# Replacing SimpleNamespace with a plain attribute-holder class for the kernel's sizes, DRAM tensors, SBUF tensors, and general-path buffers and semaphores

A Trainium2 kernel in raw Bass, reviewed for correctness before it was run.

## The reference

~~~python
import numpy as np
import jax
import jax.numpy as jnp
def _softmax(x, axis=-1):
    return jax.nn.softmax(x, axis=axis)
def _gelu(x):
    return jax.nn.gelu(x, approximate=True)
def _silu(x):
    return jax.nn.silu(x)
def _sigmoid(x):
    return jax.nn.sigmoid(x)
def _layernorm(x, axis=-1, eps=1e-05):
    m = jnp.mean(x, axis=axis, keepdims=True)
    v = jnp.var(x, axis=axis, keepdims=True)
    return (x - m) / jnp.sqrt(v + eps)
def _scatter_add(tgt, idx, src, axis=0):
    return tgt.at[idx].add(src)
def _segment_sum(src, seg, n):
    return jax.ops.segment_sum(src, seg, n)
kernel_name = 'mk_gnn_preln_d2_gnn_r8_153af7'
def setup_inputs(seed: int=0):
    np.random.seed(seed)
    _w = jnp.asarray
    def _rec_inputs():
        import jax
        import jax.numpy as jnp
        _gk = jax.random.key(seed)
        x = -0.000202 + 1 * jax.random.normal(jax.random.fold_in(_gk, 1), (6250, 64), jnp.float32)
        src = jax.random.randint(jax.random.fold_in(_gk, 2), (200000,), 0, 6250, jnp.int32)
        dst = jax.random.randint(jax.random.fold_in(_gk, 3), (200000,), 0, 6250, jnp.int32)
        _o = jnp.argsort(dst, stable=True)
        src = src[_o]
        dst = dst[_o]
        edge_type_8 = jax.random.randint(jax.random.fold_in(_gk, 12), (200000,), 0, 8, jnp.int32)
        return (x, src, dst, edge_type_8)
    x, src, dst, edge_type_8 = _rec_inputs()
    def _L0_gnn_setup():
        import jax, jax.numpy as jnp
        import numpy as np
        N_NODES = 12500
        N_EDGES = 200000
        D = 64
        def _ngcf_conv(x, W1, W2, src, dst, n_nodes):
            ones = jnp.ones(src.shape[0], dtype=x.dtype)
            deg_out = jnp.clip(jax.ops.segment_sum(ones, src, num_segments=n_nodes), 1.0)
            deg_in = jnp.clip(jax.ops.segment_sum(ones, dst, num_segments=n_nodes), 1.0)
            norm = jax.lax.rsqrt(deg_out[src] * deg_in[dst])
            h_src = x[src]
            h_dst = x[dst]
            msg = (h_src @ W1 + h_src * h_dst @ W2) * norm[:, None]
            agg = jax.ops.segment_sum(msg, dst, num_segments=n_nodes)
            return x @ W1 + agg
        key = jax.random.key(seed)
        ks = jax.random.split(key, 8)
        s = 1.0 / np.sqrt(D)
        return {'x': jax.random.normal(ks[0], (N_NODES, D), dtype=jnp.float32), 'edge_src': jax.random.randint(ks[1], (N_EDGES,), 0, N_NODES, dtype=jnp.int32), 'edge_dst': jax.random.randint(ks[2], (N_EDGES,), 0, N_NODES, dtype=jnp.int32), 'W1_1': jax.random.normal(ks[3], (D, D), dtype=jnp.float32) * s, 'W2_1': jax.random.normal(ks[4], (D, D), dtype=jnp.float32) * s, 'W1_2': jax.random.normal(ks[5], (D, D), dtype=jnp.float32) * s, 'W2_2': jax.random.normal(ks[6], (D, D), dtype=jnp.float32) * s}
    _L0_gnn_all = _L0_gnn_setup()
    _L0_gnn_in = {k: v for k, v in _L0_gnn_all.items() if k in ('W1_1', 'W2_1', 'W1_2', 'W2_2')}
    del _L0_gnn_all
    def _L1_gnn_setup():
        import jax, jax.numpy as jnp
        import numpy as np
        N_NODES = 6250
        N_EDGES = 100000
        FEAT_DIM = 64
        NUM_RELS = 8
        key = jax.random.key(seed)
        k1, k2, k3, k4, k5 = jax.random.split(key, 5)
        features = jax.random.normal(k1, (N_NODES, FEAT_DIM), dtype=jnp.float32)
        limit = np.sqrt(2.0) * np.sqrt(6.0 / (FEAT_DIM + FEAT_DIM))
        weight_r = jax.random.uniform(k2, (NUM_RELS, FEAT_DIM, FEAT_DIM), dtype=jnp.float32, minval=-limit, maxval=limit)
        src = jax.random.randint(k3, (N_EDGES,), 0, N_NODES, dtype=jnp.int64 if jax.config.jax_enable_x64 else jnp.int32)
        dst = jax.random.randint(k4, (N_EDGES,), 0, N_NODES, dtype=src.dtype)
        etype = jax.random.randint(k5, (N_EDGES,), 0, NUM_RELS, dtype=src.dtype)
        return {'features': features, 'weight_r': weight_r, 'src': src, 'dst': dst, 'etype': etype}
    _L1_gnn_all = _L1_gnn_setup()
    _L1_gnn_in = {k: v for k, v in _L1_gnn_all.items() if k in ('weight_r',)}
    del _L1_gnn_all
    return {'x': x, 'src': src, 'dst': dst, 'edge_type_8': edge_type_8, 'L0_gnn_W1_1': _L0_gnn_in['W1_1'], 'L0_gnn_W2_1': _L0_gnn_in['W2_1'], 'L0_gnn_W1_2': _L0_gnn_in['W1_2'], 'L0_gnn_W2_2': _L0_gnn_in['W2_2'], 'L1_gnn_weight_r': _L1_gnn_in['weight_r']}
def reference(x, src, dst, edge_type_8, L0_gnn_W1_1, L0_gnn_W2_1, L0_gnn_W1_2, L0_gnn_W2_2, L1_gnn_weight_r):
    import jax
    import jax.numpy as jnp
    def _L0_gnn_ref(x, edge_src, edge_dst, W1_1, W2_1, W1_2, W2_2):
        import jax, jax.numpy as jnp
        import numpy as np
        N_NODES = 12500
        N_EDGES = 200000
        D = 64
        def _ngcf_conv(x, W1, W2, src, dst, n_nodes):
            ones = jnp.ones(src.shape[0], dtype=x.dtype)
            deg_out = jnp.clip(jax.ops.segment_sum(ones, src, num_segments=n_nodes), 1.0)
            deg_in = jnp.clip(jax.ops.segment_sum(ones, dst, num_segments=n_nodes), 1.0)
            norm = jax.lax.rsqrt(deg_out[src] * deg_in[dst])
            h_src = x[src]
            h_dst = x[dst]
            msg = (h_src @ W1 + h_src * h_dst @ W2) * norm[:, None]
            agg = jax.ops.segment_sum(msg, dst, num_segments=n_nodes)
            return x @ W1 + agg
        n = x.shape[0]
        h = _ngcf_conv(x, W1_1, W2_1, edge_src, edge_dst, n)
        h = jax.nn.relu(h)
        h = _ngcf_conv(h, W1_2, W2_2, edge_src, edge_dst, n)
        return h
    def _L1_gnn_ref(features, weight_r, src, dst, etype):
        import jax, jax.numpy as jnp
        import numpy as np
        N_NODES = 6250
        N_EDGES = 100000
        FEAT_DIM = 64
        NUM_RELS = 8
        N, D = features.shape
        c = 0.2
        deg = jax.ops.segment_sum(jnp.ones(dst.shape, dtype=features.dtype), dst, num_segments=N)
        hw = jnp.einsum('nd,rdf->rnf', features, weight_r)
        msg = hw[etype, src] / deg[dst][:, None]
        M = jax.ops.segment_sum(msg, dst, num_segments=N)
        updated = jax.nn.relu(c * features + (1.0 - c) * M)
        return jnp.where((deg > 0)[:, None], updated, features)
    h = jnp.maximum(_layernorm(x, axis=-1), 0.0)
    x = x + _L0_gnn_ref(h, src, dst, L0_gnn_W1_1, L0_gnn_W2_1, L0_gnn_W1_2, L0_gnn_W2_2)
    h = jnp.maximum(_layernorm(x, axis=-1), 0.0)
    x = x + _L1_gnn_ref(h, L1_gnn_weight_r, src, dst, edge_type_8)
    return x
_drawn_inputs = setup_inputs
def setup_inputs(seed=0):
    import zlib
    import numpy as np
    out = dict(_drawn_inputs(seed))
    spreads = {}
    factors = {}
    for name, (base, spread) in spreads.items():
        noise = np.random.default_rng([zlib.crc32(name.encode()), seed]).standard_normal(out[name].shape)
        drawn = base * np.exp(spread * noise) if base else spread * noise
        out[name] = jnp.asarray(drawn.astype(out[name].dtype))
    for name, factor in factors.items():
        out[name] = (out[name] * factor).astype(out[name].dtype)
    return out
~~~

## The kernel before

This version passed the check below.

Parts that the change does not touch are left out, as marked.

~~~python
from contextlib import ExitStack
from types import SimpleNamespace
import concourse.bass as bass
from concourse import mybir
P = 128
F32 = mybir.dt.float32
BF16 = mybir.dt.bfloat16
F16 = mybir.dt.float16
I32 = mybir.dt.int32
U32 = mybir.dt.uint32
ALU = mybir.AluOpType
ACT = mybir.ActivationFunctionType
X = mybir.AxisListType.X
EPS = 1e-5
BANK = 512
GROUP = 8
ROW = 32
GROUP_TILES = 3
PIECES = 3
WIN = 128
MARGIN = 62
def sizes(N, E, D, R):
    z = SimpleNamespace(N=N, E=E, D=D, R=R)
    z.NB = -(-N // P)
    z.NP = z.NB * P
    z.DEG = z.NP // z.NB and E // N
    z.TILES = -(-E // (P * ROW)) * ROW
    z.EP = z.TILES * P
    z.QT = 14
    z.Q = z.TILES // z.QT
    z.QE = z.QT * P
    z.ROWS = z.EP // ROW
    z.TROWS = -(-(z.ROWS + 4 * GROUP_TILES) // 16) * 16
    z.SCR = ROW * (z.TROWS - 1) + P
    z.GB = P // GROUP
    z.CT = z.GB * GROUP_TILES
    z.KEYS = GROUP * z.NB
    z.STEP = 4
    z.SEG = -(-N // BANK)
    z.FLAG_GROUPS = -(-N // GROUP)
    assert z.Q * z.QT == z.TILES and z.TILES * z.STEP == z.NP and z.KEYS <= BANK
    assert z.Q <= P and z.NB <= P and E > (z.Q - 1) * z.QE
    return z
class Steps:
    def __init__(self, eng, sem):
        self.eng, self.sem, self.n = eng, sem, 0
    def did(self, instruction):
        self.n += 1
        instruction.then_inc(self.sem, 1)
    def wait(self):
        self.eng.wait_ge(self.sem, self.n)
def bcast(ap, axis, shape):
    return ap.unsqueeze(axis).broadcast_to(shape)
def layernorm_relu(v, c, z, src, dst, work, stat, eps, var_ready, root_ready, times):
    full = [P, z.NB, z.D]
    mean, var, rstd, t = (stat[:, i, :] for i in range(4))
    c.wait()
    c.did(v.tensor_reduce(mean, src, X, ALU.add))
    c.wait()
    c.did(v.tensor_scalar(mean, mean, 1.0 / z.D, None, ALU.mult))
    c.wait()
    c.did(v.tensor_tensor(dst, src, bcast(mean, 2, full), ALU.subtract))
    c.wait()
    c.did(v.tensor_tensor(work, dst, dst, ALU.mult))
    c.wait()
    c.did(v.tensor_reduce(var, work, X, ALU.add))
    c.wait()
    c.did(v.tensor_scalar(var, var, 1.0 / z.D, EPS, ALU.mult, ALU.add))
    c.wait()
    v.sem_inc(var_ready, 1)
    inverse_root(v, c, var, rstd, t, root_ready, times)
    c.did(v.tensor_tensor(dst, dst, bcast(rstd, 2, full), ALU.mult))
    c.wait()
    c.did(v.tensor_scalar(dst, dst, 0.0, None, ALU.max))
    c.wait()
def inverse_root(v, c, y, r, t, root_ready, times):
# ... lines 77 to 87 left out
def constants(nc, z, m, sem):
    made, ready = sem("constants_made"), sem("constants_ready")
    with nc.Block() as block:
        @block.gpsimd
        def _(g):
            small = dict(allow_small_or_imprecise_dtypes=True)
            g.iota(m.iota_row[:, :], pattern=[[1, BANK]], base=0, channel_multiplier=0, **small)
            g.iota(m.iota_part[:, :], pattern=[[0, 1]], base=0, channel_multiplier=1, **small)
            g.iota(m.iota_keys[:, :], pattern=[[1, z.KEYS]], base=0, channel_multiplier=0, **small)
# ... lines 97 to 109 left out
def prepare(nc, z, m, d, sem):
# ... lines 111 to 124 left out
    with ExitStack() as ctx:
        sb = lambda n, s, t: ctx.enter_context(nc.sbuf_tensor(n, s, t))
        ps = lambda n, s: ctx.enter_context(nc.psum_tensor(n, s, F32))
# ... lines 128 to 151 left out
        with nc.Block() as block:
            @block.sync
            def _(sp):
# ... lines 155 to 164 left out
                for f, t in enumerate((low, key)):
                    sp.dma_start(d.scr[f, 0:z.EP].rearrange("(q e) -> q e", e=z.QE), t[:, :]).then_inc(scr_out, 16)
                    sp.dma_start(d.scr[f, z.EP:z.SCR].rearrange("(q e) -> q e", q=16), pad[:, f, :]).then_inc(scr_out, 16)
                sp.wait_ge(scr_out, 64)
                for f in range(2):
                    rows = bass.AP(d.scr.tensor, f * z.SCR, [[ROW, z.TROWS], [1, P]])
                    sp.dma_start(d.rows[:, f, :], rows).then_inc(rows_out, 16)
                sp.wait_ge(rows_out, 32)
            @block.scalar
            def _(a):
# ... lines 175 to 177 left out
                for i, w in enumerate((d.w1_1, d.w2_1, d.w1_2, d.w2_2)):
                    a.dma_start(m.w12[z.D * (i % 2):z.D * (i % 2) + z.D, i // 2, :], w).then_inc(w_in, 16)
                a.dma_start(m.w3[:, :, :], d.w3.rearrange("r d f -> d r f")).then_inc(w_in, 16)
                a.wait_ge(var_ready, 1)
                a.activation(m.stat[:, 2, :], m.stat[:, 1, :], ACT.Sqrt).then_inc(root_ready, 1)
                a.wait_ge(w_in, 80)
            @block.gpsimd
# ... lines 185 to 205 left out
            def _(t):
# ... lines 207 to 211 left out
                t.wait_ge(c_copied, 1)
                t.transpose(p_misc[0:z.GB, 0:z.NB], cnt[:, :], m.ident[0:z.NB, 0:z.NB]).then_inc(ct_made, 1)
                t.wait_ge(ct_copied, 1)
                t.matmul(p_cnt[0:z.NB, 64:64 + z.GB], cnt_t[:, :], m.before[0:z.GB, 0:z.GB], start=True, stop=False)
                t.matmul(p_cnt[0:z.NB, 64:64 + z.GB], m.before[0:z.NB, 0:z.NB], total_b[:, :],
                         start=False, stop=True).then_inc(pre_made, 1)
                t.wait_ge(bad_ready, 1)
                t.matmul(p_misc[0:1, 256:257], bad1[:, :], m.ones[:, 0:1], start=True, stop=True).then_inc(bad_made, 1)
                for n, (f, t0, cntt) in enumerate(flat_groups):
                    if n >= 4:
# ... lines 222 to 227 left out
                for k in range(z.CT // 4):
# ... lines 229 to 233 left out
                    for f in range(2):
                        for j in range(4):
                            at = (f * 4 + j) * z.NB
                            mm = t.transpose(turn[(len(flat_groups) + k) % 4][:, at:at + z.NB],
                                             got[:, (k % 4) * 4 + j, f, :], m.ident[0:z.NB, 0:z.NB])
                    mm.then_inc(turned, 1)
            @block.vector
            def _(v):
# ... lines 242 to 333 left out
                for k in range(z.CT // 4):
                    v.wait_ge(turned, k + 1)
                    bank = turn[(len(flat_groups) + k) % 4]
                    half = 4 * z.NB
# ... lines 338 to 345 left out
def build(nc, z, m, d, sem):
# ... lines 347 to 352 left out
    with ExitStack() as ctx:
        sb = lambda n, s, t: ctx.enter_context(nc.sbuf_tensor(n, s, t))
# ... lines 355 to 357 left out
        bank = [ctx.enter_context(nc.psum_tensor(f"pair{i}", [P, 2, BANK], F32)) for i in range(2)]
        degree = ctx.enter_context(nc.psum_tensor("degree", [P, BANK], F32))
        general = general_buffers(nc, z, ctx, "deg")
        gsem = general_semaphores(sem, "deg")
        with nc.Block() as block:
            @block.vector
            def _(v):
# ... lines 365 to 367 left out
                with v.Else():
                    with v.Fori(0, z.NB) as b:
                        for k in range(4):
                            v.wait_ge(group_made, z.GB * b + 4 * (k + 1))
                            v.tensor_tensor(low[:, k % 2, :, :], m.iota_low[:, :, :],
                                            bcast(m.low[:, bass.ds(z.CT * b + 12 * k, 12)], 1, [P, P, 12]),
# ... lines 374 to 384 left out
            def _(t):
                bad = t.value_load(m.flag[0:1, 0:1], min_val=0, max_val=1024)
                with t.If(bad > 0):
                    general_tensor(t, z, m, general, gsem, "degree")
                with t.Else():
                    t.sem_inc(group_made, 8)
                    t.sem_inc(pair_copied, 2)
                    t.matmul(degree[:, 0:z.KEYS], m.zeros[0:1, 0:P], m.zeros[0:1, 0:z.KEYS], start=True, stop=False)
                    def degrees_of(q):
                        for c in range(2):
                            mm = t.matmul(degree[:, 0:z.KEYS], m.ident16[:, :], a_buf[:, q, c, :],
                                          start=False, stop=False)
                        return mm
                    with t.Fori(0, z.NB) as b:
                        for q in range(pairs):
                            t.wait_ge(pair_copied, pairs * b + (q + 1))
                            for c in range(2):
                                g = 2 * q + c
                                if g % 4 == 0:
                                    t.wait_ge(low_hot, 4 * b + (g // 4 + 1))
                                t.wait_ge(key_hot, z.GB * b + (g + 1))
                                for j in range(GROUP_TILES):
                                    at = g * GROUP_TILES + j
                                    mm = t.matmul(bank[q % 2][:, c, 0:z.KEYS], low[:, at // 12 % 2, :, at % 12],
                                                  keys[:, at // 12 % 2, at % 12, :],
                                                  start=(j == 0), stop=(j == GROUP_TILES - 1))
                                mm.then_inc(group_made, 1)
                            if q >= 1:
                                t.wait_ge(pair_copied, pairs * b + (q + 2))
                                degrees_of(q - 1)
                        t.wait_ge(pair_copied, pairs * b + (pairs + 2))
                        degrees_of(pairs - 1)
                    t.matmul(degree[:, 0:z.KEYS], m.zeros[0:1, 0:P], m.zeros[0:1, 0:z.KEYS],
                             start=False, stop=True).then_inc(deg_made, 1)
            @block.scalar
            def _(a):
                bad = a.value_load(m.flag[0:1, 0:1], min_val=0, max_val=1024)
                with a.If(bad > 0):
                    general_scalar(a, z, m, general, gsem, "degree")
                with a.Else():
                    with a.Fori(0, z.NB) as b:
                        for q in range(pairs):
                            if q % (pairs // 2) == 0:
                                a.wait_ge(stored[q // (pairs // 2)], 16 * b + 16)
                            a.wait_ge(group_made, z.GB * b + (8 + 2 * (q + 1)))
                            a.copy(a_buf[:, q, :, :], bank[q % 2][:, :, 0:z.KEYS]).then_inc(pair_copied, 1)
            @block.gpsimd
            def _(g):
                bad = g.value_load(m.flag[0:1, 0:1], min_val=0, max_val=1024)
                with g.If(bad > 0):
                    general_gpsimd(g, z, m, d, general, gsem, "degree")
            @block.sync
            def _(sp):
                bad = sp.value_load(m.flag[0:1, 0:1], min_val=0, max_val=1024)
                with sp.If(bad > 0):
                    sp.nop(nofuse=True)
                with sp.Else():
                    sp.sem_inc(stored[0], 16)
                    sp.sem_inc(stored[1], 16)
                    flat = a_buf[:, :, :, :].rearrange("p q c k -> p (q c k)")
                    with sp.Fori(0, z.NB) as b:
                        for h in range(2):
                            sp.wait_ge(pair_copied, pairs * b + (2 + pairs // 2 * (h + 1)))
                            sp.nop(nofuse=True)
                            sp.dma_start(d.a[bass.ds(b, 1), :, h * half:(h + 1) * half].rearrange("b p k -> (b p) k"),
                                         flat[:, h * half:(h + 1) * half]).then_inc(stored[h], 16)
                    for h in range(2):
                        sp.wait_ge(stored[h], 16 * (z.NB + 1))
def general_semaphores(sem, tag):
    return SimpleNamespace(**{n: sem(f"general_{tag}_{n}") for n in (
        "hot", "index", "rows", "used", "summed", "moved", "staged", "turned", "placed", "own")})
def general_buffers(nc, z, ctx, tag):
    sb = lambda n, s, t: ctx.enter_context(nc.sbuf_tensor(f"{n}_{tag}", s, t))
    return SimpleNamespace(
        rows=sb("general_rows", [P, 8, z.D + 1], F32),
        hot=sb("general_hot", [P, 8, BANK], F32),
        index=sb("general_index", [P, 8], U32),
        place=sb("general_place", [P, z.TILES], F32),
        sums=sb("general_sums", [z.D + 1, z.SEG * BANK], F32),
        stage=sb("general_stage", [z.D + 1, P], F32),
        acc=ctx.enter_context(nc.psum_tensor(f"general_acc_{tag}", [P, BANK], F32)),
        turn=ctx.enter_context(nc.psum_tensor(f"general_turn_{tag}", [P, BANK], F32)),
    )
def general_width(z, kind):
    return {"degree": 1, "sum": z.D + 1, "relation": z.D}[kind]
def general_vector(v, z, m, w, s, kind):
    groups = z.TILES // 8
    c = Steps(v, s.own)
    c.did(v.memset(w.rows[:, :, z.D:z.D + 1], 1.0))
    if kind == "degree":
        c.did(v.tensor_copy(w.place[:, :], m.src_index[:, :]))
    else:
        c.did(v.tensor_tensor(w.place[:, :], m.in_window[:, :], m.tile_base[:, :], ALU.add))
    c.wait()
    v.sem_inc(s.moved, 1)
    with v.Fori(0, z.SEG) as p:
        with v.Fori(0, groups) as i:
            v.wait_ge(s.used, p * groups + i + 1)
            for j in range(8):
                ins = v.tensor_scalar(w.hot[:, j, :], m.iota_row[:, :], w.place[:, bass.ds(8 * i + j, 1)], None,
                                      ALU.is_equal)
            ins.then_inc(s.hot, 1)
        v.wait_ge(s.summed, p + 1)
        v.tensor_copy(w.sums[0:general_width(z, kind), bass.ds(BANK * p, BANK)],
                      w.acc[0:general_width(z, kind), :]).then_inc(s.own, 1)
        v.tensor_scalar(w.place[:, :], w.place[:, :], -float(BANK), None, ALU.add).then_inc(s.own, 1)
        v.wait_ge(s.own, 2 * p + (c.n + 2))
        v.sem_inc(s.moved, 1)
    with v.Fori(0, z.NB) as b:
        v.wait_ge(s.turned, b + 1)
        if kind == "degree":
            v.tensor_copy(m.deg_out[:, bass.ds(b, 1)], w.turn[:, 0:1]).then_inc(s.placed, 1)
        else:
            if kind == "sum":
                v.tensor_copy(m.deg_in[:, bass.ds(b, 1)], w.turn[:, z.D:z.D + 1])
            v.tensor_copy(m.s[:, bass.ds(b, 1), :].rearrange("p b f -> p (b f)"), w.turn[:, 0:z.D]).then_inc(s.placed, 1)
    v.wait_ge(s.placed, z.NB + 1)
def general_tensor(t, z, m, w, s, kind):
    groups = z.TILES // 8
    R = general_width(z, kind)
    t.sem_inc(s.used, 1)
    with t.Fori(0, z.SEG) as p:
        t.wait_ge(s.moved, p + 1)
        t.nop(nofuse=True)
        t.matmul(w.acc[0:R, :], m.zeros[0:1, 0:R], m.zeros[0:1, :], start=True, stop=False)
        with t.Fori(0, groups) as i:
            t.wait_ge(s.hot, p * groups + i + 1)
            if kind != "degree":
                t.wait_ge(s.rows, (p * groups + i) * 128 + 128)
            t.nop(nofuse=True)
            for j in range(8):
                rows = m.ones[:, 0:1] if kind == "degree" else w.rows[:, j, 0:R]
                mm = t.matmul(w.acc[0:R, :], rows, w.hot[:, j, :], start=False, stop=False)
            mm.then_inc(s.used, 1)
        t.matmul(w.acc[0:R, :], m.zeros[0:1, 0:R], m.zeros[0:1, :], start=False, stop=True).then_inc(s.summed, 1)
    t.sem_inc(s.placed, 1)
    with t.Fori(0, z.NB) as b:
        t.wait_ge(s.placed, b + 1)
        t.wait_ge(s.staged, b + 1)
        t.nop(nofuse=True)
        t.transpose(w.turn[:, 0:R], w.stage[0:R, :], m.ident[0:R, 0:R]).then_inc(s.turned, 1)
def general_scalar(a, z, m, w, s, kind):
    groups = z.TILES // 8
    R = general_width(z, kind)
    if kind != "degree":
        index = m.src_index if kind == "sum" else m.row_index
        with a.Fori(0, z.SEG) as p:
            with a.Fori(0, groups) as i:
                a.wait_ge(s.used, p * groups + i + 1)
                a.copy(w.index[:, :], index[:, bass.ds(8 * i, 8)]).then_inc(s.index, 1)
    a.wait_ge(s.moved, z.SEG + 1)
    with a.Fori(0, z.NB) as b:
        a.wait_ge(s.placed, b + 1)
        a.copy(w.stage[0:R, :], w.sums[0:R, bass.ds(P * b, P)]).then_inc(s.staged, 1)
def general_gpsimd(g, z, m, d, w, s, kind):
    if kind == "degree":
# ... lines 541 to 544 left out
    with g.Fori(0, z.SEG) as p:
        with g.Fori(0, groups) as i:
            g.wait_ge(s.index, p * groups + i + 1)
            g.nop(nofuse=True)
            for j in range(8):
                g.indirect_dma_start(w.rows[:, j, 0:z.D], None, table,
                                     bass.IndirectOffsetOnAxis(ap=w.index[:, j:j + 1], axis=0)).then_inc(s.rows, 16)
def parts(nc, z, m, d, sem, layer):
    y_ready, root_ready, step, g_ready, g_out = (sem(f"{n}{layer}") for n in (
        "degree_ready", "degree_root", "parts_step", "g_ready", "g_stored"))
    full = [P, z.NB, z.D]
    with ExitStack() as ctx:
        rest = ctx.enter_context(nc.sbuf_tensor(f"rest{layer}", full, F32))
        with nc.Block() as block:
# ... lines 559 to 582 left out
            def _(a):
                if layer == 0:
                    a.wait_ge(y_ready, 1)
                    a.activation(m.do[:, :], m.stat[:, 0, :], ACT.Sqrt).then_inc(root_ready, 1)
            @block.sync
            def _(sp):
                bad = sp.value_load(m.flag[0:1, 0:1], min_val=0, max_val=1024)
                with sp.If(bad > 0):
                    sp.wait_ge(g_ready, 1)
                    sp.dma_start(d.g_table.rearrange("(b p) f -> p b f", p=P), m.s[:, :, :]).then_inc(g_out, 16)
                    sp.wait_ge(g_out, 16)
def aggregate(nc, z, m, d, sem, layer):
# ... lines 595 to 598 left out
    with ExitStack() as ctx:
        a_in = ctx.enter_context(nc.sbuf_tensor(f"a_in{layer}", [P, 3, z.GB * z.KEYS], BF16))
        bank = [ctx.enter_context(nc.psum_tensor(f"sums{layer}{i}", [P, BANK], F32)) for i in range(3)]
# ... lines 602 to 610 left out
        with nc.Block() as block:
# ... lines 612 to 640 left out
            def _(v):
# ... lines 642 to 644 left out
                with v.Else():
                    def sums(b, i, u):
                        v.wait_ge(blocks_made, b + 4)
                        if layer == 0:
# ... lines 649 to 661 left out
            def _(a):
# ... lines 663 to 665 left out
                if layer == 0:
                    a.wait_ge(y_ready, 1)
                    a.activation(m.di[:, :], m.stat[:, 0, :], ACT.Sqrt).then_inc(root_ready, 1)
            @block.gpsimd
            def _(g):
# ... lines 671 to 673 left out
CHUNK = 7
HALVES = ((0, 4), (4, 3))
def convolve(nc, z, m, d, sem, layer):
# ... lines 677 to 679 left out
    with ExitStack() as ctx:
        sb = lambda n, s: ctx.enter_context(nc.sbuf_tensor(n, s, F32))
# ... lines 682 to 684 left out
        tb = [ctx.enter_context(nc.psum_tensor(f"uv_turn{layer}{i}", [P, BANK], F32)) for i in range(2)]
        ob = [ctx.enter_context(nc.psum_tensor(f"conv_out{layer}{i}", [P, BANK], F32)) for i in range(2)]
        with nc.Block() as block:
            @block.vector
            def _(v):
                steps = 8
                with v.Fori(0, z.NB // CHUNK) as i:
                    own = 0
                    def did(ins):
                        nonlocal own
                        own += 1
                        ins.then_inc(step, 1)
                        v.wait_ge(step, i * steps + own)
                    for h, (b0, n) in enumerate(HALVES):
                        at = bass.ds(CHUNK * i + b0, n)
                        v.wait_ge(turned, 2 * i + (h + 1))
                        did(v.tensor_tensor(ds_[h][:, :, :], m.s[:, at, :], bcast(m.di[:, at], 2, [P, n, z.D]), ALU.mult))
                        did(v.tensor_tensor(uv[h][:, :, 0, :], ds_[h][:, :, :], m.h[:, at, :], ALU.add))
# ... lines 703 to 714 left out
            def _(t):
# ... lines 716 to 718 left out
                with t.Fori(0, z.NB // CHUNK) as i:
                    for h, (b0, n) in enumerate(HALVES):
                        t.wait_ge(uv_ready, 2 * i + (h + 1))
                        t.wait_ge(uvt_ready, 2 * i + (h + 1))
                        for j in range(n):
                            mm = t.transpose(tb[h][:, j * P:(j + 1) * P], uv[h][:, j, :, :].rearrange("p k f -> p (k f)"),
                                             m.ident[:, :])
                        mm.then_inc(turned, 1)
                    for h, (b0, n) in enumerate(HALVES):
                        t.wait_ge(uvt_ready, 2 * i + (h + 3))
                        t.wait_ge(used, 2 * i + (h + 1))
                        for j in range(n):
                            mm = t.matmul(ob[h][:, j * z.D:(j + 1) * z.D], uvt[h][:, j * P:(j + 1) * P],
# ... lines 732 to 734 left out
            def _(a):
                with a.Fori(0, z.NB // CHUNK) as i:
                    for h, (b0, n) in enumerate(HALVES):
                        a.wait_ge(turned, 2 * i + (h + 3))
                        a.copy(uvt[h][:, :], tb[h][:, 0:n * P]).then_inc(uvt_ready, 1)
def norm_again(nc, z, m, sem):
    var_ready, root_ready, step = sem("var1_ready"), sem("root1_ready"), sem("norm1_step")
    with nc.Block() as block:
# ... lines 743 to 747 left out
        def _(a):
            a.wait_ge(var_ready, 1)
            a.activation(m.stat[:, 2, :], m.stat[:, 1, :], ACT.Sqrt).then_inc(root_ready, 1)
def relation_table(nc, z, m, d, sem):
    staged, turned, ht_ready, block_made, by_scalar, by_vector = (sem(n) for n in (
        "h_staged", "h_turned", "ht_ready", "table_made", "copied_by_scalar", "copied_by_vector"))
    stored = [sem(f"table_stored{i}") for i in range(2)]
    RF = z.R * z.D
    with ExitStack() as ctx:
        sb = lambda n, s: ctx.enter_context(nc.sbuf_tensor(n, s, F32))
# ... lines 758 to 760 left out
        tb = [ctx.enter_context(nc.psum_tensor(f"h_turn{i}", [P, BANK], F32)) for i in range(2)]
        bank = [ctx.enter_context(nc.psum_tensor(f"table{i}", [P, BANK], F32)) for i in range(4)]
        with nc.Block() as block:
            @block.tensor
            def _(t):
                for s, n in ((turned, 2), (ht_ready, 2), (by_scalar, 2), (by_vector, 1)):
                    t.sem_inc(s, n)
                with t.Fori(0, z.NB // CHUNK) as i:
                    for h, (b0, n) in enumerate(HALVES):
                        t.wait_ge(staged, 2 * i + (h + 1))
                        t.wait_ge(ht_ready, 2 * i + (h + 1))
                        t.nop(nofuse=True)
                        for j in range(n):
                            mm = t.transpose(tb[h][0:z.D, j * P:(j + 1) * P], hs[h][:, j, :], m.ident[:, :])
                        mm.then_inc(turned, 1)
                    for h, (b0, n) in enumerate(HALVES):
                        t.wait_ge(ht_ready, 2 * i + (h + 3))
# ... lines 778 to 787 left out
            def _(a):
                with a.Fori(0, z.NB // CHUNK) as i:
                    for h, (b0, n) in enumerate(HALVES):
                        a.wait_ge(turned, 2 * i + (h + 1))
                        a.copy(hs[h][:, :, :], m.h[:, bass.ds(CHUNK * i + b0, n), :]).then_inc(staged, 1)
                    for h, (b0, n) in enumerate(HALVES):
                        a.wait_ge(stored[h], 16 * i + 16)
# ... lines 795 to 799 left out
            def _(v):
                with v.Fori(0, z.NB // CHUNK) as i:
                    for h, (b0, n) in enumerate(HALVES):
                        v.wait_ge(turned, 2 * i + (h + 3))
                        v.tensor_copy(ht[h][:, :], tb[h][0:z.D, 0:n * P]).then_inc(ht_ready, 1)
                    for h, (b0, n) in enumerate(HALVES):
# ... lines 806 to 824 left out
GATHERS = 8
SLOTS = 4
def relate(nc, z, m, d, sem):
# ... lines 828 to 834 left out
    with ExitStack() as ctx:
        sb = lambda n, s, t: ctx.enter_context(nc.sbuf_tensor(n, s, t))
# ... lines 837 to 842 left out
        bank = [ctx.enter_context(nc.psum_tensor(f"window{i}", [P, BANK], F32)) for i in range(SLOTS)]
        tb = bank[0:2]
        gsem = general_semaphores(sem, "relation")
        with nc.Block() as block:
            @block.scalar
            def _(a):
# ... lines 849 to 851 left out
                with a.Else():
                    with a.Fori(0, iters) as i:
                        for k in range(SLOTS):
                            a.wait_ge(used, SLOTS * i + (k + 1))
                            a.copy(index[:, k, :], m.row_index[:, bass.ds(GATHERS * (SLOTS * i + k), GATHERS)])\
                             .then_inc(index_ready, 1)
                    a.wait_ge(added, SLOTS * (iters + 1))
                    with a.Fori(0, z.NB // CHUNK) as i:
                        for h, (b0, n) in enumerate(HALVES):
                            a.wait_ge(turned, 2 * i + (h + 1))
                            a.copy(stage[h][:, :], sums[:, bass.ds(P * (CHUNK * i + b0) + MARGIN, n * P)])\
                             .then_inc(staged, 1)
            @block.gpsimd
            def _(g):
# ... lines 866 to 879 left out
            def _(v):
# ... lines 881 to 883 left out
                with v.Else():
                    v.memset(sums, 0.0).then_inc(added, SLOTS)
                    with v.Fori(0, iters) as i:
                        for k in range(SLOTS):
                            v.wait_ge(used, SLOTS * i + (k + 3))
                            v.tensor_tensor(hot[:, k % 2, :, :], bcast(m.iota_row[:, 0:WIN], 1, [P, GATHERS, WIN]),
                                            bcast(m.in_window[:, bass.ds(GATHERS * (SLOTS * i + k), GATHERS)], 2,
                                                  [P, GATHERS, WIN]), ALU.is_equal).then_inc(hot_ready, 1)
                            v.wait_ge(used, SLOTS * i + (k + 1 + SLOTS))
                            v.wait_ge(added, SLOTS * i + (k + SLOTS))
                            at = sums[:, bass.ds(z.STEP * GATHERS * (SLOTS * i + k), span)]
                            v.tensor_tensor(at, bank[k][0:z.D, 0:span], at, ALU.add).then_inc(added, 1)
                    with v.Fori(0, z.NB // CHUNK) as i:
                        for h, (b0, n) in enumerate(HALVES):
                            v.wait_ge(turned, 2 * i + (h + 3))
                            v.tensor_copy(m.s[:, bass.ds(CHUNK * i + b0, n), :],
                                          tb[h][:, 0:n * z.D].rearrange("p (b f) -> p b f", b=n)).then_inc(placed, 1)
            @block.tensor
            def _(t):
                bad = t.value_load(m.flag[0:1, 0:1], min_val=0, max_val=1024)
                with t.If(bad > 0):
                    general_tensor(t, z, m, general, gsem, "relation")
                with t.Else():
                    t.sem_inc(used, SLOTS)
                    with t.Fori(0, iters) as i:
                        for k in range(SLOTS):
                            t.wait_ge(added, SLOTS * i + (k + 1))
                            t.nop(nofuse=True)
                            t.matmul(bank[k][0:z.D, 0:span], m.zeros[0:1, 0:z.D], m.zeros[0:1, 0:span],
                                     start=True, stop=False)
                            t.wait_ge(hot_ready, SLOTS * i + (k + 1))
                            t.wait_ge(rows_in[k], 16 * GATHERS * i + 16 * GATHERS)
                            t.nop(nofuse=True)
                            for j in range(GATHERS):
                                mm = t.matmul(bank[k][0:z.D, z.STEP * j:z.STEP * j + WIN], rows[:, k, j, :],
                                              hot[:, k % 2, j, :], start=False, stop=(j == GATHERS - 1))
                            mm.then_inc(used, 1)
                    t.wait_ge(added, SLOTS * (iters + 1))
                    t.sem_inc(turned, 2)
                    t.sem_inc(placed, 2)
                    with t.Fori(0, z.NB // CHUNK) as i:
                        for h, (b0, n) in enumerate(HALVES):
                            t.wait_ge(staged, 2 * i + (h + 1))
                            t.wait_ge(placed, 2 * i + (h + 1))
                            t.nop(nofuse=True)
                            for j in range(n):
                                mm = t.transpose(tb[h][:, j * z.D:(j + 1) * z.D], stage[h][:, j * P:(j + 1) * P],
                                                 m.ident[0:z.D, 0:z.D])
                            mm.then_inc(turned, 1)
def finish(nc, z, m, d, sem):
    step, ready, out_sem = sem("finish_step"), sem("out_ready"), sem("out_stored")
    full = [P, z.NB, z.D]
    rem = z.N - (z.NB - 1) * P
    with nc.Block() as block:
        @block.vector
        def _(v):
            c = Steps(v, step)
            some, factor_h, factor_m = (m.stat[:, i, :] for i in range(3))
            c.did(v.tensor_scalar(some, m.deg_in[:, :], 0.0, None, ALU.is_gt))
            c.did(v.tensor_scalar(factor_m, m.deg_in[:, :], 1.0, None, ALU.max))
            c.wait()
            c.did(v.tensor_scalar(factor_h, some, 0.2 - 1.0, 1.0, ALU.mult, ALU.add))
            c.did(v.reciprocal(factor_m, factor_m))
            c.wait()
            c.did(v.tensor_scalar(factor_m, factor_m, 1.0 - 0.2, None, ALU.mult))
            c.did(v.tensor_tensor(m.h[:, :, :], m.h[:, :, :], bcast(factor_h, 2, full), ALU.mult))
            c.wait()
            c.did(v.tensor_tensor(m.s[:, :, :], m.s[:, :, :], bcast(factor_m, 2, full), ALU.mult))
            c.wait()
            c.did(v.tensor_tensor(m.s[:, :, :], m.s[:, :, :], m.h[:, :, :], ALU.add))
            c.wait()
            c.did(v.scalar_tensor_tensor(out=m.s[:, :, :], in0=m.s[:, :, :], scalar=0.0, in1=m.x[:, :, :],
                                         op0=ALU.max, op1=ALU.add))
            c.wait()
            v.sem_inc(ready, 1)
        @block.sync
        def _(sp):
            sp.wait_ge(ready, 1)
            sp.dma_start(d.out[0:(z.NB - 1) * P, :].rearrange("(b p) f -> p b f", p=P),
                         m.s[:, 0:z.NB - 1, :]).then_inc(out_sem, 16)
            sp.dma_start(d.out[(z.NB - 1) * P:z.N, :], m.s[0:rem, z.NB - 1, :]).then_inc(out_sem, 16)
            sp.wait_ge(out_sem, 32)
def program(nc, x, src, dst, etype, w1_1, w2_1, w1_2, w2_2, w3, out, stop=None):
    z = sizes(x.shape[0], src.shape[0], x.shape[1], w3.shape[0])
    dram = lambda n, s, t: nc.dram_tensor(n, s, t, kind="Internal").ap()
    d = SimpleNamespace(
        x=x, src=src, dst=dst, etype=etype, w1_1=w1_1, w2_1=w2_1, w1_2=w1_2, w2_2=w2_2, w3=w3, out=out,
        scr=dram("edge_fields", (2, z.SCR), F32),
        rows=dram("edge_rows", (z.TROWS, 2, P), F32),
        a=dram("adjacency", (z.NB, P, z.GB * z.KEYS), BF16),
        g_table=dram("g_rows", (z.NP, z.D), F32),
        t_table=dram("relation_rows", (z.NP, z.R, z.D), F32),
    )
    with ExitStack() as ctx:
        sb = lambda n, s, t: ctx.enter_context(nc.sbuf_tensor(n, s, t))
        sem = lambda n: ctx.enter_context(nc.semaphore(n))
        nodes = [P, z.NB, z.D]
        m = SimpleNamespace(
            x=sb("x", nodes, F32), h=sb("h", nodes, F32), s=sb("s", nodes, F32),
            low=sb("low", [P, z.NB * z.CT], BF16), key=sb("key", [P, z.NB * z.CT], F32),
            row_index=sb("row_index", [P, z.TILES], U32), src_index=sb("src_index", [P, z.TILES], U32),
            in_window=sb("in_window", [P, z.TILES], F32), tile_base=sb("tile_base", [P, z.TILES], F32),
            deg_out=sb("deg_out", [P, z.NB], F32), deg_in=sb("deg_in", [P, z.NB], F32),
            do=sb("do", [P, z.NB], F32), di=sb("di", [P, z.NB], F32), stat=sb("stat", [P, 4, z.NB], F32),
            w12=sb("w12", [P, 2, z.D], F32), w3=sb("w3", [z.D, z.R, z.D], F32),
            iota_row=sb("iota_row", [P, BANK], F32), iota_part=sb("iota_part", [P, 1], F32),
            iota_keys=sb("iota_keys", [P, z.KEYS], F16), iota_low=sb("iota_low", [P, P, 12], BF16),
            ident=sb("ident", [P, P], F32), ident16=sb("ident16", [P, P], BF16), before=sb("before", [P, P], F32),
            zeros=sb("zeros", [P, BANK], F32), ones=sb("ones", [P, 1], F32), ones16=sb("ones16", [P, 1, 2], BF16),
            flag=sb("flag", [1, 1], I32),
        )
        def later():
            m.parts = sb("parts", [P, z.NB, PIECES * z.D + 1], BF16)
        stages = [
            lambda: constants(nc, z, m, sem),
            lambda: prepare(nc, z, m, d, sem),
            later,
            lambda: build(nc, z, m, d, sem),
            lambda: parts(nc, z, m, d, sem, 0),
            lambda: aggregate(nc, z, m, d, sem, 0),
            lambda: convolve(nc, z, m, d, sem, 0),
            lambda: parts(nc, z, m, d, sem, 1),
            lambda: aggregate(nc, z, m, d, sem, 1),
            lambda: convolve(nc, z, m, d, sem, 1),
            lambda: norm_again(nc, z, m, sem),
            lambda: relation_table(nc, z, m, d, sem),
            lambda: relate(nc, z, m, d, sem),
            lambda: finish(nc, z, m, d, sem),
        ]
        for stage in stages[:stop]:
            stage()
        return m
_INS = ["x", "src", "dst", "edge_type_8", "L0_gnn_W1_1", "L0_gnn_W2_1", "L0_gnn_W1_2", "L0_gnn_W2_2",
        "L1_gnn_weight_r"]
def kernel(**inputs):
    import numpy as np
    import concourse.bacc as bacc
    from concourse.bass_utils import run_bass_kernel_spmd
    nc = bacc.Bacc("TRN2", target_bir_lowering=False, num_devices=1)
    arrays, args = {}, []
    for name in _INS:
        a = np.ascontiguousarray(inputs[name])
        arrays[f"in_{name}"] = a
        args.append(nc.dram_tensor(f"in_{name}", a.shape, mybir.dt.from_np(a.dtype), kind="ExternalInput").ap())
    args.append(nc.dram_tensor("out", inputs["x"].shape, F32, kind="ExternalOutput").ap())
    program(nc, *args)
    return run_bass_kernel_spmd(nc, [arrays], core_ids=[0]).results[0]["out"]
~~~

## The change

The kernel groups its handles in records: sizes in `z`, DRAM tensors in `d`, long-lived SBUF tensors in `m`, and the fallback path's buffers and semaphores in two more. The change drops the `types.SimpleNamespace` import and builds each record from an empty class `Named`, one attribute assignment per field. Names, shapes, dtypes and creation order are kept, so the emitted program should be the same as before.

~~~diff
--- before.py
+++ after.py
@@ -1,6 +1,5 @@
 from contextlib import ExitStack
-from types import SimpleNamespace
 import concourse.bass as bass
 from concourse import mybir
 P = 128
 F32 = mybir.dt.float32
@@ -18,10 +17,16 @@
 GROUP_TILES = 3
 PIECES = 3
 WIN = 128
 MARGIN = 62
+class Named:
+    pass
 def sizes(N, E, D, R):
-    z = SimpleNamespace(N=N, E=E, D=D, R=R)
+    z = Named()
+    z.N = N
+    z.E = E
+    z.D = D
+    z.R = R
     z.NB = -(-N // P)
     z.NP = z.NB * P
     z.DEG = z.NP // z.NB and E // N
     z.TILES = -(-E // (P * ROW)) * ROW
@@ -450,22 +455,32 @@
                                          flat[:, h * half:(h + 1) * half]).then_inc(stored[h], 16)
                     for h in range(2):
                         sp.wait_ge(stored[h], 16 * (z.NB + 1))
 def general_semaphores(sem, tag):
-    return SimpleNamespace(**{n: sem(f"general_{tag}_{n}") for n in (
-        "hot", "index", "rows", "used", "summed", "moved", "staged", "turned", "placed", "own")})
+    it = Named()
+    it.hot = sem(f"general_{tag}_hot")
+    it.index = sem(f"general_{tag}_index")
+    it.rows = sem(f"general_{tag}_rows")
+    it.used = sem(f"general_{tag}_used")
+    it.summed = sem(f"general_{tag}_summed")
+    it.moved = sem(f"general_{tag}_moved")
+    it.staged = sem(f"general_{tag}_staged")
+    it.turned = sem(f"general_{tag}_turned")
+    it.placed = sem(f"general_{tag}_placed")
+    it.own = sem(f"general_{tag}_own")
+    return it
 def general_buffers(nc, z, ctx, tag):
     sb = lambda n, s, t: ctx.enter_context(nc.sbuf_tensor(f"{n}_{tag}", s, t))
-    return SimpleNamespace(
-        rows=sb("general_rows", [P, 8, z.D + 1], F32),
-        hot=sb("general_hot", [P, 8, BANK], F32),
-        index=sb("general_index", [P, 8], U32),
-        place=sb("general_place", [P, z.TILES], F32),
-        sums=sb("general_sums", [z.D + 1, z.SEG * BANK], F32),
-        stage=sb("general_stage", [z.D + 1, P], F32),
-        acc=ctx.enter_context(nc.psum_tensor(f"general_acc_{tag}", [P, BANK], F32)),
-        turn=ctx.enter_context(nc.psum_tensor(f"general_turn_{tag}", [P, BANK], F32)),
-    )
+    it = Named()
+    it.rows = sb("general_rows", [P, 8, z.D + 1], F32)
+    it.hot = sb("general_hot", [P, 8, BANK], F32)
+    it.index = sb("general_index", [P, 8], U32)
+    it.place = sb("general_place", [P, z.TILES], F32)
+    it.sums = sb("general_sums", [z.D + 1, z.SEG * BANK], F32)
+    it.stage = sb("general_stage", [z.D + 1, P], F32)
+    it.acc = ctx.enter_context(nc.psum_tensor(f"general_acc_{tag}", [P, BANK], F32))
+    it.turn = ctx.enter_context(nc.psum_tensor(f"general_turn_{tag}", [P, BANK], F32))
+    return it
 def general_width(z, kind):
     return {"degree": 1, "sum": z.D + 1, "relation": z.D}[kind]
 def general_vector(v, z, m, w, s, kind):
     groups = z.TILES // 8
@@ -965,34 +980,56 @@
             sp.wait_ge(out_sem, 32)
 def program(nc, x, src, dst, etype, w1_1, w2_1, w1_2, w2_2, w3, out, stop=None):
     z = sizes(x.shape[0], src.shape[0], x.shape[1], w3.shape[0])
     dram = lambda n, s, t: nc.dram_tensor(n, s, t, kind="Internal").ap()
-    d = SimpleNamespace(
-        x=x, src=src, dst=dst, etype=etype, w1_1=w1_1, w2_1=w2_1, w1_2=w1_2, w2_2=w2_2, w3=w3, out=out,
-        scr=dram("edge_fields", (2, z.SCR), F32),
-        rows=dram("edge_rows", (z.TROWS, 2, P), F32),
-        a=dram("adjacency", (z.NB, P, z.GB * z.KEYS), BF16),
-        g_table=dram("g_rows", (z.NP, z.D), F32),
-        t_table=dram("relation_rows", (z.NP, z.R, z.D), F32),
-    )
+    d = Named()
+    d.x = x
+    d.src = src
+    d.dst = dst
+    d.etype = etype
+    d.w1_1 = w1_1
+    d.w2_1 = w2_1
+    d.w1_2 = w1_2
+    d.w2_2 = w2_2
+    d.w3 = w3
+    d.out = out
+    d.scr = dram("edge_fields", (2, z.SCR), F32)
+    d.rows = dram("edge_rows", (z.TROWS, 2, P), F32)
+    d.a = dram("adjacency", (z.NB, P, z.GB * z.KEYS), BF16)
+    d.g_table = dram("g_rows", (z.NP, z.D), F32)
+    d.t_table = dram("relation_rows", (z.NP, z.R, z.D), F32)
     with ExitStack() as ctx:
         sb = lambda n, s, t: ctx.enter_context(nc.sbuf_tensor(n, s, t))
         sem = lambda n: ctx.enter_context(nc.semaphore(n))
         nodes = [P, z.NB, z.D]
-        m = SimpleNamespace(
-            x=sb("x", nodes, F32), h=sb("h", nodes, F32), s=sb("s", nodes, F32),
-            low=sb("low", [P, z.NB * z.CT], BF16), key=sb("key", [P, z.NB * z.CT], F32),
-            row_index=sb("row_index", [P, z.TILES], U32), src_index=sb("src_index", [P, z.TILES], U32),
-            in_window=sb("in_window", [P, z.TILES], F32), tile_base=sb("tile_base", [P, z.TILES], F32),
-            deg_out=sb("deg_out", [P, z.NB], F32), deg_in=sb("deg_in", [P, z.NB], F32),
-            do=sb("do", [P, z.NB], F32), di=sb("di", [P, z.NB], F32), stat=sb("stat", [P, 4, z.NB], F32),
-            w12=sb("w12", [P, 2, z.D], F32), w3=sb("w3", [z.D, z.R, z.D], F32),
-            iota_row=sb("iota_row", [P, BANK], F32), iota_part=sb("iota_part", [P, 1], F32),
-            iota_keys=sb("iota_keys", [P, z.KEYS], F16), iota_low=sb("iota_low", [P, P, 12], BF16),
-            ident=sb("ident", [P, P], F32), ident16=sb("ident16", [P, P], BF16), before=sb("before", [P, P], F32),
-            zeros=sb("zeros", [P, BANK], F32), ones=sb("ones", [P, 1], F32), ones16=sb("ones16", [P, 1, 2], BF16),
-            flag=sb("flag", [1, 1], I32),
-        )
+        m = Named()
+        m.x = sb("x", nodes, F32)
+        m.h = sb("h", nodes, F32)
+        m.s = sb("s", nodes, F32)
+        m.low = sb("low", [P, z.NB * z.CT], BF16)
+        m.key = sb("key", [P, z.NB * z.CT], F32)
+        m.row_index = sb("row_index", [P, z.TILES], U32)
+        m.src_index = sb("src_index", [P, z.TILES], U32)
+        m.in_window = sb("in_window", [P, z.TILES], F32)
+        m.tile_base = sb("tile_base", [P, z.TILES], F32)
+        m.deg_out = sb("deg_out", [P, z.NB], F32)
+        m.deg_in = sb("deg_in", [P, z.NB], F32)
+        m.do = sb("do", [P, z.NB], F32)
+        m.di = sb("di", [P, z.NB], F32)
+        m.stat = sb("stat", [P, 4, z.NB], F32)
+        m.w12 = sb("w12", [P, 2, z.D], F32)
+        m.w3 = sb("w3", [z.D, z.R, z.D], F32)
+        m.iota_row = sb("iota_row", [P, BANK], F32)
+        m.iota_part = sb("iota_part", [P, 1], F32)
+        m.iota_keys = sb("iota_keys", [P, z.KEYS], F16)
+        m.iota_low = sb("iota_low", [P, P, 12], BF16)
+        m.ident = sb("ident", [P, P], F32)
+        m.ident16 = sb("ident16", [P, P], BF16)
+        m.before = sb("before", [P, P], F32)
+        m.zeros = sb("zeros", [P, BANK], F32)
+        m.ones = sb("ones", [P, 1], F32)
+        m.ones16 = sb("ones16", [P, 1, 2], BF16)
+        m.flag = sb("flag", [1, 1], I32)
         def later():
             m.parts = sb("parts", [P, z.NB, PIECES * z.D + 1], BF16)
         stages = [
             lambda: constants(nc, z, m, sem),
~~~

## The check

The check is the build for the chip, then a run in the instruction-level simulator with its race detector on. The run must end, and the outputs must be finite and agree with the reference within bounds. The ways it can end:

A. it passes
B. a data race: two accesses to the same memory (SBUF, PSUM or DRAM) that nothing orders, a PSUM bank conflict among them
C. a semaphore race: a wait that different increments can meet, or an increment or clear that is not ordered with a wait and can change what the wait sees
D. deadlock or hang: instructions wait on each other for ever, whether the build finds the cycle, the simulator stops, or the run times out
E. NaN or inf turns up in an output or on the way
F. wrong values: finite, but they differ from the reference by more than the check allows
G. a read of memory that was never written or still holds another tile's data, or an access out of bounds
H. the build refuses the kernel: no space, an operand or instruction that the hardware rules do not allow, or a check of the builder such as low-precision accumulation
I. the chip stops the program with an error

## The review, before the run

The diff touches only host-side Python that runs while the kernel is traced. It can do harm in ways such as a lost or misspelt field, a changed shape or dtype, a changed allocation order, or a use of the removed import that survives.

**Record `z`.** `SimpleNamespace(N=N, E=E, D=D, R=R)` becomes four assignments, and the derived fields follow unchanged. With N=6250 and E=200000:
- NB=49, NP=6272, TILES=49·32=1568, QT=14, Q=112, QE=1792.
- 112·14=1568 and 1568·4=6272.
- KEYS=392 is at most 512, and 200000 exceeds 111·1792=198912.

All the asserts hold as before.

**Record `d`.** Ten passed-in handles and five `dram(...)` tensors are present: `scr`, `rows`, `a`, `g_table`, `t_table`. Names, shapes and dtypes match, and creation order is the same. `w1_1`, `w2_1`, `w1_2` and `w2_2` are each bound to the argument of the same name, so no weight is swapped.

**Record `m`.** The old call has 27 tensors and the new code has 27. Compared pair by pair from `x` to `flag`, every shape and dtype agrees. That includes the odd ones: `iota_keys` F16, `iota_low` `[P, P, 12]` BF16, `ones16` `[P, 1, 2]` BF16, `w3` `[z.D, z.R, z.D]`, and `flag` `[1, 1]` I32. Keyword arguments are evaluated left to right, and the new statements keep that order. The `ExitStack` therefore enters the tensors in the same sequence, and addresses and SBUF use do not move.

**Late field.** `later()` still runs `m.parts = sb("parts", ...)`. `Named` has no `__slots__`, so the assignment works. It remains the third stage, after `prepare` has released its buffers.

**General buffers.** Six SBUF tensors come first, then PSUM `acc` and `turn`, in the old order and with the same tag suffix. In `build`, the two `pair` tensors take 4 banks, `degree` 1 and these 2. That is 7 of 8, unchanged.

**General semaphores.** The old comprehension made ten in the order hot, index, rows, used, summed, moved, staged, turned, placed, own. The new code makes the same ten in that order with the same `general_{tag}_...` names. Each field gets its own semaphore, with no copy-and-paste duplicate. A duplicate such as `it.used = sem(..."summed")` would have given the field the wrong semaphore name, and there is none.

**Aliasing between records.** State is set on instances, and the class body is only `pass`. A second `general_buffers` or `general_semaphores` call returns a fresh object, so tags cannot overwrite each other.

**Synchronisation.** No wait, increment or instruction is edited. Spot checks on visible code agree:
- `group_made` is preloaded with 8 and gains 16 per block. Scalar's `z.GB * b + (8 + 2 * (q + 1))` means pair q is complete.
- `pair_copied` is preloaded with 2. Tensor's wait for `pairs * b + (q + 1)` means copy q-2 has freed `bank[q % 2]`.
- `stored[h]` is preloaded with 16. The copy's wait for `16 * b + 16` means the previous block's DMA from that half has landed, and the final wait is `16 * (z.NB + 1)`.
- In `relate`, `added` starts with `SLOTS` from the memset and gains `SLOTS` per iteration. That meets the final `SLOTS * (iters + 1)`.

**Numerics and uninitialised reads.** No operand, constant or memset changed, so values match the passing version.

**Least trusted place.** The removed line `from types import SimpleNamespace` is the one to doubt. A remaining use would raise NameError at build. All five visible uses (`sizes`, `general_semaphores`, `general_buffers`, `d`, `m`) are converted. The elided parts hold stage bodies, and the visible stages bind locals and call the two helpers. Nothing visible needs `SimpleNamespace` behaviour such as repr or equality.

Chances: A 97%, B 0.4%, C 0.3%, D 0.3%, E 0.2%, F 0.4%, G 0.2%, H 1%, I 0.2%.

Forecast: A

## The result

The version passed the check.

## Which parts matter

Each of these was run through the same check:

- the change without its part at lines 2 to 2 (from `from types import SimpleNamespace`) of the kernel before: passed the check

## Why

The change replaces how Python records are built during tracing. It edits no instruction, wait or increment, so the version holds if each record ends up with the same fields bound to the same objects in the same order. The check passed, and so did the run that kept the import line.

**The import.** `from types import SimpleNamespace` is gone. Each of its five printed uses is rewritten to `Named()`: `z`, the two general helpers, `d` and `m`. A use left behind would have raised NameError once tracing reached it, and the build would have stopped. The run with the import kept also passed, so removing that line had no effect on the outcome.

**Separate instances.** Each record is made by calling the class, as in `d = Named()` and `m = Named()`. Writing `Named` without the call would have put all fields on one class object. Then `m.x = sb("x", nodes, F32)` would have replaced `d.x = x`, and `it.rows` would have replaced `d.rows`. The parentheses keep the names apart, and each call of a general helper gets a fresh object.

**Order of allocation.** Keyword arguments are evaluated left to right, and the assignments follow the same order. All 27 tensors of `m` enter the `ExitStack` from `x` to `flag` as before. `general_buffers` still enters six SBUF tensors, then `acc` and `turn`. In `build` the printed PSUM tensors still come to 4 + 1 + 2 = 7 banks of 8.

**Shapes and dtypes.** The fields most open to a retyping slip agree on both sides:
- `m.iota_keys = sb("iota_keys", [P, z.KEYS], F16)`
- `m.iota_low = sb("iota_low", [P, P, 12], BF16)`
- `m.ones16 = sb("ones16", [P, 1, 2], BF16)`
- `m.flag = sb("flag", [1, 1], I32)`

**Bindings of equal shape.** Exchanging two of the four matrices `d.w1_1`, `d.w2_1`, `d.w1_2` and `d.w2_2` would have given the build no shape or dtype mismatch to refuse, and wrong values would be expected. Each is bound to the argument of its own name.

**Semaphores.** The loop over names became ten lines, each of the form `it.used = sem(f"general_{tag}_used")`. A pasted duplicate would have given a field the wrong semaphore name, for instance one that another line already requests. All ten fields match their names.

**Late fields.** `m.parts = sb(...)` inside `later()` needs an object that accepts new attributes. `class Named` with only `pass` does.

**Not settled.** No listing of the emitted program is shown, so its identity with the earlier one rests on reading. The printed result does not say whether the run took a `bad > 0` branch. If it did not, the values and ordering of the general path were not exercised, and only its tracing was. No run made to take each general path is shown. Each slip described above is likewise not run.

## On a chip

By the code, the change leaves every instruction, address and semaphore as it was, so it adds no new question for a chip, though a chip run of either version is not shown. The general path in particular stays open, because no run shown is known to have taken the `bad > 0` branch.

## The review in hindsight

The forecast was right. The deciding step was the pairwise comparison: "The old call has 27 tensors and the new code has 27", followed by shapes, dtypes and the remark that "Keyword arguments are evaluated left to right". That turned a change that looks harmless into one shown to preserve allocation.

The review also named the removed import as the least trusted place and closed it by listing the five visible uses. The pass without the import agrees with that reading. The run with the import kept does not test it, since a use left behind would have resolved there.

Its point on "Aliasing between records" was correct but could have named a collision. `d` and `m` both have a field `x`, and `d` and the general buffers both have `rows`, so separate instances are necessary here and not merely tidy.

One real limit went unmentioned. The general helpers feed code under `If(bad > 0)`, and a pass need not execute that code. For the ten semaphore assignments, the line-by-line reading is stronger evidence than the run. The semaphore spot checks were sound but concerned lines that the change does not touch.

## What to carry to other kernels

When a change only regroups handles, compare the two lists field by field: count, name, shape, dtype, and the order in which buffers are allocated. Look hardest at fields of equal shape and at lines made by copying, since a swap there can build without complaint. Check that every record is its own instance when two records share a field name. Where the handles serve a branch chosen at run time, do not count a pass as a test of that branch unless the run is known to take it.
